# A change to a kernel

A Trainium2 kernel in Tile for eight cores. Each change is traced through the code before it is run; then its result is given, and at the end why.

## The reference

~~~python
import numpy as np
import jax
import jax.numpy as jnp
def _softmax(x, axis=-1):
    return jax.nn.softmax(x, axis=axis)
def _gelu(x):
    return jax.nn.gelu(x, approximate=True)
def _silu(x):
    return jax.nn.silu(x)
def _sigmoid(x):
    return jax.nn.sigmoid(x)
def _layernorm(x, axis=-1, eps=1e-05):
    m = jnp.mean(x, axis=axis, keepdims=True)
    v = jnp.var(x, axis=axis, keepdims=True)
    return (x - m) / jnp.sqrt(v + eps)
def _scatter_add(tgt, idx, src, axis=0):
    return tgt.at[idx].add(src)
def _segment_sum(src, seg, n):
    return jax.ops.segment_sum(src, seg, n)
kernel_name = 'mk_prb_d1_jaxref_r4_7df91a'
def setup_float32(seed: int=0):
    np.random.seed(seed)
    _w = jnp.asarray
    def _L0_attn_setup():
        import math
        import jax, jax.numpy as jnp
        import numpy as np
        IN_F, OUT_F, HID = (1024, 1024, 1024)
        WINDOW, STRIPES = (6, 3)
        def make_sparse_mask(n_in=IN_F, n_out=OUT_F, window=WINDOW, stripes=STRIPES):
            m = np.zeros((n_in, n_out), dtype=np.float32)
            stride = int(math.sqrt(n_in))
            for k in range(stripes):
                ps = stride * k
                for i in range(0, n_in, window):
                    m[ps + i:ps + i + window, i:i + window] = 1.0
            mb = m.astype(bool)
            return jnp.asarray((mb | mb.T).astype(np.float32))
        key = jax.random.key(0)
        k1, k2, k3, k4 = jax.random.split(key, 4)
        scale = 1.0 / math.sqrt(IN_F)
        x = jax.random.normal(k1, (8, 192, IN_F), dtype=jnp.float32)
        w1 = jax.random.normal(k2, (HID, IN_F), dtype=jnp.float32) * scale
        w2 = jax.random.normal(k3, (OUT_F, HID), dtype=jnp.float32) * scale
        b2 = jax.random.normal(k4, (OUT_F,), dtype=jnp.float32) * scale
        return {'x': x, 'w1': w1, 'w2': w2, 'b2': b2, 'sparse_mask': make_sparse_mask()}
    _L0_attn_in = _L0_attn_setup()
    def _L0_ffn_setup():
        import jax, jax.numpy as jnp
        import numpy as np
        E4M3_MAX = 448.0
        E5M2_MAX = 57344.0
        EPS = 1e-12
        IN_FEATURES = 1024
        OUT_FEATURES = 1024
        BATCH, SEQ = (1, 512)
        def _amax_to_scale(amax, fp8_max):
            return fp8_max / jnp.maximum(amax, EPS)
        def _to_fp8_saturated(t, fp8_max, fp8_dtype):
            return jnp.clip(t, -fp8_max, fp8_max).astype(fp8_dtype)
        key = jax.random.key(0)
        kx, kw, kb = jax.random.split(key, 3)
        x = jax.random.normal(kx, (BATCH, SEQ, IN_FEATURES), dtype=jnp.float32)
        weight = jax.random.normal(kw, (OUT_FEATURES, IN_FEATURES), dtype=jnp.float32) * 0.02
        bias = jax.random.normal(kb, (OUT_FEATURES,), dtype=jnp.float32) * 0.02
        return {'x': x, 'weight': weight, 'bias': bias}
    _L0_ffn_in = _L0_ffn_setup()
    _d = {'L0_attn_x': _L0_attn_in['x'], 'L0_attn_w1': _L0_attn_in['w1'], 'L0_attn_w2': _L0_attn_in['w2'], 'L0_attn_b2': _L0_attn_in['b2'], 'L0_attn_sparse_mask': _L0_attn_in['sparse_mask'], 'L0_ffn_weight': _L0_ffn_in['weight'], 'L0_ffn_bias': _L0_ffn_in['bias']}
    _x0 = _d['L0_attn_x']
    _d['L0_attn_x'] = jax.random.normal(jax.random.fold_in(jax.random.key(0), 1), (8, 512, 1024), dtype=_x0.dtype)
    del _x0
    return _d
def reference_float32(L0_attn_x, L0_attn_w1, L0_attn_w2, L0_attn_b2, L0_attn_sparse_mask, L0_ffn_weight, L0_ffn_bias):
    def _L0_attn_ref(x, w1, w2, b2, sparse_mask):
        import math
        import jax, jax.numpy as jnp
        import numpy as np
        IN_F, OUT_F, HID = (1024, 1024, 1024)
        WINDOW, STRIPES = (6, 3)
        def make_sparse_mask(n_in=IN_F, n_out=OUT_F, window=WINDOW, stripes=STRIPES):
            m = np.zeros((n_in, n_out), dtype=np.float32)
            stride = int(math.sqrt(n_in))
            for k in range(stripes):
                ps = stride * k
                for i in range(0, n_in, window):
                    m[ps + i:ps + i + window, i:i + window] = 1.0
            mb = m.astype(bool)
            return jnp.asarray((mb | mb.T).astype(np.float32))
        attn = jnp.einsum('ds,td->st', w1, w2) * sparse_mask
        y = jnp.einsum('bds,st->bdt', x, attn) + b2
        return jax.nn.gelu(y, approximate=False)
    def _L0_ffn_ref(x, weight, bias):
        import jax, jax.numpy as jnp
        import numpy as np
        E4M3_MAX = 448.0
        E5M2_MAX = 57344.0
        EPS = 1e-12
        IN_FEATURES = 1024
        OUT_FEATURES = 1024
        BATCH, SEQ = (1, 512)
        def _amax_to_scale(amax, fp8_max):
            return fp8_max / jnp.maximum(amax, EPS)
        def _to_fp8_saturated(t, fp8_max, fp8_dtype):
            return jnp.clip(t, -fp8_max, fp8_max).astype(fp8_dtype)
        w_amax = jnp.max(jnp.abs(weight))
        w_scale = _amax_to_scale(w_amax, E4M3_MAX)
        w_q = _to_fp8_saturated(weight * w_scale, E4M3_MAX, jnp.float8_e4m3fn)
        x_amax = jnp.max(jnp.abs(x))
        x_scale = _amax_to_scale(x_amax, E5M2_MAX)
        x_q = _to_fp8_saturated(x * x_scale, E5M2_MAX, jnp.float8_e5m2)
        acc = jnp.einsum('bsk,nk->bsn', x_q.astype(jnp.float32), w_q.astype(jnp.float32))
        out = acc * (1.0 / x_scale) * (1.0 / w_scale) + bias
        return out
    x = L0_attn_x
    xn = _layernorm(x, axis=-1)
    x = x + _L0_attn_ref(xn, L0_attn_w1, L0_attn_w2, L0_attn_b2, L0_attn_sparse_mask) + _L0_ffn_ref(xn, L0_ffn_weight, L0_ffn_bias)
    return x
_drawn_inputs = setup_float32
def setup_float32(seed=0):
    import zlib
    import numpy as np
    out = dict(_drawn_inputs(seed))
    spreads = {}
    factors = {'L0_attn_b2': 4.58, 'L0_ffn_bias': 3.428}
    for name, (base, spread) in spreads.items():
        noise = np.random.default_rng([zlib.crc32(name.encode()), seed]).standard_normal(out[name].shape)
        drawn = base * np.exp(spread * noise) if base else spread * noise
        out[name] = jnp.asarray(drawn.astype(out[name].dtype))
    for name, factor in factors.items():
        out[name] = (out[name] * factor).astype(out[name].dtype)
    return out
def setup_inputs():
    return {k: jnp.asarray(v).astype(jnp.bfloat16) for k, v in setup_float32(0).items()}
def reference(**inputs):
    out = reference_float32(**{k: v.astype(jnp.float32) for k, v in inputs.items()})
    return jax.tree.map(lambda v: v.astype(jnp.bfloat16), out)
~~~

## The kernel

This version passes the check below.

~~~python
from concourse import bass, mybir
from concourse.libnrt import PhysicalAddress, get_dma_mask_from_physical, logical_to_physical_core_id
from concourse.masks import make_identity
F32 = mybir.dt.float32
BF = mybir.dt.bfloat16
ALU = mybir.AluOpType
ACT = mybir.ActivationFunctionType
AX = mybir.AxisListType
CORES = ("core_a", "core_b", "hbm")
C_X = float(2**21 + 1)
C_W = float(2**20 + 1)
def input_shard_spec():
    return {
        "L0_attn_x": (CORES, None, None),
        "L0_attn_w1": (None, "core_a"),
        "L0_attn_sparse_mask": ("core_a", None),
    }
def kernel(tc, ins, outs):
    nc = tc.nc
    x_d, w1_d, w2_d = ins["L0_attn_x"], ins["L0_attn_w1"], ins["L0_attn_w2"]
    b2_d, mask_d = ins["L0_attn_b2"], ins["L0_attn_sparse_mask"]
    fw_d, fb_d = ins["L0_ffn_weight"], ins["L0_ffn_bias"]
    out_d = outs[0]
    groups = [[(i, n0 + h, 256) for h in (0, 256)]
              for i, n0 in ((0, 0), (1, 0), (2, 0), (0, 512), (3, 0), (1, 512), (2, 512))]
    groups += [[(3, 512, 256)], [(3, 768, 128), (3, 896, 128)]]
    pieces = [piece for group in groups for piece in group]
    with (
        tc.sbuf_pool(name="const", bufs=1) as cp,
        tc.sbuf_pool(name="work", bufs=2) as wp,
        tc.psum_pool(name="ptp", bufs=2) as ptp,
        tc.psum_pool(name="pacc", bufs=1) as pacc,
        tc.manual_schedule(),
    ):
        fw = cp.tile([128, 1024], BF, name="fw")
        x = [cp.tile([128, 1024], BF, name=f"x{i}") for i in range(4)]
        w2 = cp.tile([128, 2, 1024], BF, name="w2")
        w1 = [cp.tile([128, 2, 512], BF, name=f"w1_{k}") for k in range(4)]
        mask = cp.tile([128, 4, 2, 128], BF, name="mask")
        fbB = cp.tile([128, 1024], BF, name="fbB")
        b2B = cp.tile([128, 1024], BF, name="b2B")
        attn_mine = {(0, m): cp.tile([128, 2, 128], BF, name=f"attn_mine0{m}") for m in range(2)}
        attn_all = {(0, m): cp.tile([128, 8, 2, 128], BF, name=f"attn_all0{m}") for m in range(2)}
        attn_mine1 = cp.tile([128, 4, 128], BF, name="attn_mine1")
        attn_all1 = cp.tile([128, 8, 4, 128], BF, name="attn_all1")
        fwT = cp.tile([128, 2, 8, 64], BF, name="fwT")
        fwT_abs = cp.tile([128, 2, 8, 64], BF, name="fwT_abs")
        wqT_mine = [cp.tile([128, 8, 64], BF, name=f"wqT_mine{c}") for c in range(2)]
        wqT_all = {(0, m): cp.tile([128, 8, 4, 64], BF, name=f"wqT_all0{m}") for m in range(2)}
        wqT_all1 = cp.tile([128, 8, 8, 64], BF, name="wqT_all1")
        wm_mine = cp.tile([128, 1], F32, name="wm_mine")
        wm_all = cp.tile([128, 8, 1], F32, name="wm_all")
        xm_mine = cp.tile([128, 1], F32, name="xm_mine")
        xm_all = cp.tile([128, 8, 1], F32, name="xm_all")
        o = [cp.tile([128, n], BF, name=f"o{j}") for j, (_, _, n) in enumerate(pieces)]
        o_all = [cp.tile([128, 7, n], BF, name=f"o_all{j}") for j, (_, _, n) in enumerate(pieces)]
        bank = [pacc.tile([128, 512], F32, name=f"bank{n}") for n in range(6)]
        b2row = cp.tile([1, 1024], BF, name="b2row")
        w1v = w1_d[:, :].rearrange("(k p) s -> p k s", p=128)
        maskv = mask_d[:, :].rearrange("(i p) t -> p i t", p=128)
        def load_x(eng, i):
            eng.dma_start(out=x[i][:], in_=x_d[0, i * 128 : (i + 1) * 128, :])
        def load_w1(eng, k):
            eng.dma_start(out=w1[k][:], in_=w1v[:, 2 * k : 2 * k + 2, :])
        def load_w2(c):
            nc.sync.dma_start(out=w2[:, c, :], in_=w2_d[bass.ds(quarter * 128 + c * 512, 128), :])
        def load_mask(c):
            nc.sync.dma_start(out=mask[:, :, c, :], in_=maskv[:, :, bass.ds(quarter * 128 + c * 512, 128)])
        load_x(nc.sync, 0)
        load_x(nc.scalar, 1)
        load_w1(nc.scalar, 0)
        pid = nc.sync.partition_id()
        quarter = pid % 4
        load_w2(0)
        load_w1(nc.sync, 1)
        load_w1(nc.scalar, 2)
        nc.scalar.dma_start(out=b2row[:], in_=b2_d[:].rearrange("(o t) -> o t", o=1))
        load_w1(nc.sync, 3)
        load_mask(0)
        for c in range(2):
            nc.sync.dma_start(out=fw[c * 64 : (c + 1) * 64, :], in_=fw_d[bass.ds(pid * 64 + c * 512, 64), :])
        load_w2(1)
        load_x(nc.sync, 2)
        load_x(nc.sync, 3)
        warm = cp.tile([128, 512], BF, name="warm")
        nc.vector.memset(warm[:], 0.0)
        dummy = cp.tile([128, 8], BF, name="dummy")
        nc.scalar.activation(out=dummy[:], in_=warm[:, 0:8], func=ACT.Gelu)
        ident = cp.tile([128, 128], F32, name="ident")
        identb = cp.tile([128, 128], BF, name="identb")
        make_identity(nc, ident[:])
        nc.vector.tensor_copy(out=identb[:], in_=ident[:])
        ones = cp.tile([1, 128], F32, name="ones")
        nc.vector.memset(ones[:], 1.0)
        onesb = cp.tile([1, 128], BF, name="onesb")
        nc.vector.memset(onesb[:], 1.0)
        eps = cp.tile([128, 1], F32, name="eps")
        nc.vector.memset(eps[:], 1e-5)
        mhalf = cp.tile([128, 4], F32, name="mhalf")
        nc.vector.memset(mhalf[:], -0.5)
        def pe_warm(count):
            for _ in range(count):
                nc.tensor.matmul(bank[5][:], warm[:, 0:128], warm[:], start=True, stop=True)
        stats = cp.tile([128, 4, 2, 6], F32, name="stats")
        mv = [cp.tile([128, 2], F32, name=f"mv{i}") for i in range(4)]
        rstd_t = cp.tile([128, 4], F32, name="rstd_t")
        nm_t = cp.tile([128, 4], F32, name="nm_t")
        rstd = [rstd_t[:, i : i + 1] for i in range(4)]
        nm = [nm_t[:, i : i + 1] for i in range(4)]
        nmr_t = cp.tile([128, 4], F32, name="nmr_t")
        nmr = [nmr_t[:, i : i + 1] for i in range(4)]
        ss_t = cp.tile([128, 4], F32, name="ss_t")
        xhi = cp.tile([128, 4], F32, name="xhi")
        xlo = cp.tile([128, 4], F32, name="xlo")
        g = [cp.tile([128, 2, 512], BF, name=f"g{i}") for i in range(4)]
        xnT = [cp.tile([128, 8, 128], BF, name=f"xnT{i}") for i in range(4)]
        xqT = [cp.tile([128, 8, 128], BF, name=f"xqT{i}") for i in range(4)]
        def partition_max(col, dst, n):
            p = bank[5][:, n * 128 : (n + 1) * 128]
            nc.tensor.matmul(p, col.to_broadcast([128, 128]), ident[:], start=False, stop=True, skip_group_check=True)
            nc.vector.tensor_reduce(out=dst, in_=p, axis=AX.X, op=ALU.max)
        def global_scale(all_, limit, name):
            m = cp.tile([128, 1], F32, name=name + "_m")
            nc.vector.tensor_reduce(out=m[:], in_=all_[:, :, 0], axis=AX.X, op=ALU.max)
            sc = cp.tile([128, 2], F32, name=name + "_s")
            nc.vector.tensor_scalar(out=sc[:, 1:2], in0=m[:], scalar1=1e-12, scalar2=1.0 / limit,
                                    op0=ALU.max, op1=ALU.mult)
            nc.vector.reciprocal(out=sc[:, 0:1], in_=sc[:, 1:2])
            return sc
        def rstd_ops(i):
            nc.gpsimd.tensor_tensor(out=rstd[i], in0=rstd[i], in1=mhalf[:, 0:1], op=ALU.pow)
            nc.gpsimd.tensor_tensor(out=nmr[i], in0=nm[i], in1=rstd[i], op=ALU.mult)
        def bn_half(i, h):
            nc.vector.bn_stats(out=stats[:, i, h, :], in_=x[i][:, h * 512 : (h + 1) * 512])
        def bn(i):
            bn_half(i, 0)
            bn_half(i, 1)
            bn_end(i)
        def bn_end(i):
            nc.vector.bn_aggr(out=mv[i][:], in_=stats[:, i, :, :])
            nc.vector.tensor_scalar(out=rstd[i], in0=mv[i][:, 1:2], scalar1=eps[:], scalar2=None, op0=ALU.add)
            nc.vector.tensor_scalar(out=nm[i], in0=mv[i][:, 0:1], scalar1=-1.0, scalar2=None, op0=ALU.mult)
            rstd_ops(i)
        def act_mean(i):
            nc.scalar.activation(out=fbB[:], in_=x[i][:], func=ACT.Identity, scale=-1.0 / 1024.0, accum_out=nm[i])
        def dve_mean(i):
            nc.vector.tensor_scalar(out=junk[0], in0=x[i][:], scalar1=-1.0 / 1024.0, scalar2=None, op0=ALU.mult, op1=ALU.add,
                                    accum_out=nm[i])
        def act_square(i):
            nc.scalar.activation(out=fbB[:], in_=x[i][:], func=ACT.Square, bias=nm[i], accum_out=ss_t[:, i : i + 1])
        def act_stats_end(lo, hi):
            nc.gpsimd.tensor_scalar(out=rstd_t[:, lo:hi], in0=ss_t[:, lo:hi], scalar1=1.0 / 1024.0, scalar2=eps[:],
                                    op0=ALU.mult, op1=ALU.add)
            nc.gpsimd.tensor_tensor(out=rstd_t[:, lo:hi], in0=rstd_t[:, lo:hi], in1=mhalf[:, lo:hi], op=ALU.pow)
            nc.gpsimd.tensor_tensor(out=nmr_t[:, lo:hi], in0=nm_t[:, lo:hi], in1=rstd_t[:, lo:hi], op=ALU.mult)
        junk = [xqT[i][:].rearrange("p k n -> p (k n)") for i in (1, 2, 3)]
        def extremes(i, junks):
            for dst, op, junk in ((xhi, ALU.max, junks[0]), (xlo, ALU.min, junks[1])):
                nc.vector.tensor_scalar(out=junk, in0=x[i][:], scalar1=nm[i], scalar2=None, op0=ALU.add, op1=op,
                                        accum_out=dst[:, i : i + 1])
        def row_amax():
            xcol = cp.tile([128, 1], F32, name="xcol")
            nc.vector.scalar_tensor_tensor(out=xhi[:], in0=xlo[:], scalar=-1.0, in1=xhi[:], op0=ALU.mult, op1=ALU.max)
            nc.vector.tensor_tensor_reduce(out=xlo[:], in0=xhi[:], in1=rstd_t[:], scale=1.0, scalar=0.0, op0=ALU.mult,
                                           op1=ALU.max, accum_out=xcol[:])
            return xcol
        xn = {}
        def normalize(i):
            xn[i] = wp.tile([128, 1024], BF, name="xn", bufs=2)
            nc.gpsimd.tensor_scalar(out=xn[i][:], in0=x[i][:], scalar1=rstd[i], scalar2=nmr[i],
                                    op0=ALU.mult, op1=ALU.add)
        def normalize_act(i):
            xn[i] = wp.tile([128, 1024], BF, name="xn", bufs=2)
            nc.scalar.activation(out=xn[i][:], in_=x[i][:], func=ACT.Identity, scale=rstd[i], bias=nmr[i])
        def transposes(src):
            p = ptp.tile([128, 8, 128], BF, name="tp")
            for k in range(8):
                nc.tensor.transpose(p[:, k, :], src[:, k * 128 : (k + 1) * 128], identb[:])
            return p
        def transpose8(src, dst):
            p = transposes(src)
            nc.scalar.copy(out=dst, in_=p[:])
        with tc.collective(
            replica_groups=[list(range(8))],
            shared_outs=[t[:] for t in [*attn_all.values(), *wqT_all.values(), attn_all1, wqT_all1, wm_all, xm_all, *o_all]],
            sems=8 + len(pieces),
        ) as cc:
            s_wm, s_xm = cc.sems[:2]
            s_attn, s_wq = cc.sems[2:5], cc.sems[5:8]
            s_o = cc.sems[8:]
            def bcast(dst, src, sem):
                inc = cc.remote_dma_broadcast_einops(dst, src, remote_sem=sem, repeat="R p f -> S p R f")
                cc.wait_inc(sem, inc, acquire=[dst])
            pe_warm(12)
            bn(0)
            normalize(0)
            extremes(0, junk)
            w2T = cp.tile([128, 2, 8, 128], BF, name="w2T")
            p = transposes(w2[:, 0, :])
            for h in range(2):
                nc.scalar.copy(out=w2T[:, 0, 4 * h : 4 * h + 4, :], in_=p[:, 4 * h : 4 * h + 4, :])
            def b2_start(i):
                nc.tensor.matmul(bank[i][:], onesb[:], b2row[:, 0:512], start=True, stop=True)
            b2_start(0)
            transpose8(xn[0], xnT[0][:])
            bn(1)
            normalize(1)
            extremes(1, junk)
            KS = [0, 1, 4, 5, 2, 3, 6, 7]
            def attn_mm(c, ks):
                def mm(i, k):
                    nc.tensor.matmul(bank[3 + c][:, i * 128 : i * 128 + 128],
                                     w1[k // 2][:, k % 2, i * 128 : (i + 1) * 128],
                                     w2T[:, c, k, :], start=(k == KS[0] and i == 0), stop=(k == KS[-1] and i == 3))
                for k in ks:
                    for i in range(4):
                        mm(i, k)
            def attn_mask(m):
                nc.vector.tensor_tensor(out=attn_mine[0, m][:], op=ALU.mult, in1=mask[:, 2 * m : 2 * m + 2, 0, :],
                                        in0=bank[3][:, m * 256 : m * 256 + 256].rearrange("p (h t) -> p h t", h=2))
            def attn_send(m):
                bcast(attn_all[0, m][:].rearrange("p r h t -> p r (h t)"),
                      attn_mine[0, m][:].rearrange("p h t -> p (h t)"), s_attn[m])
            def attn_rows(c, m, h, a, lo, hi):
                r = slice(a * 4 + lo // 128, a * 4 + hi // 128)
                return attn_all[0, m][:, r, h, :] if c == 0 else attn_all1[:, r, 2 * m + h, :]
            def wq_cols(c, m, r0, rn, k):
                return wqT_all[0, m][:, r0 : r0 + rn, k, :] if c == 0 else wqT_all1[:, r0 : r0 + rn, 4 * m + k, :]
            xb = [cp.tile([128, 2, 512], F32, name=f"xb{i}") for i in range(4)]
            def bias(i, c):
                cs = slice(c * 512, (c + 1) * 512)
                nc.gpsimd.tensor_tensor(out=xb[i][:, c, :], in0=x[i][:, cs], in1=fbB[:, cs], op=ALU.add)
            def y_pre(p, c, t0=0, t1=512):
                nc.scalar.copy(out=p[:, t0:t1], in_=b2B[:, c * 512 + t0 : c * 512 + t1])
            def y_part(p, i, c, lo, hi, t0=0, t1=512):
                for e in range(lo, hi):
                    m, a, h = e // 4, e // 2 % 2, e % 2
                    nc.tensor.matmul(p[:, t0:t1], xnT[i][:, 4 * a + 2 * m + h, :], attn_rows(c, m, h, a, t0, t1),
                                     start=False, stop=(e == 7), skip_group_check=True)
            def gelu(p, i, c, t0=0, t1=512):
                nc.scalar.activation(out=g[i][:, c, t0:t1], in_=p[:, t0:t1], func=ACT.Gelu)
            attn_mm(0, KS)
            b2_start(1)
            b2_start(2)
            for m in range(2):
                attn_mask(m)
                attn_send(m)
            nc.vector.memset(mask[:, 0, 1, 0:1], 0.0)
            load_mask(1)
            nc.scalar.activation(out=fwT_abs[:].rearrange("p c k n -> p (c k n)"), in_=fw[:], func=ACT.Abs)
            wcol = cp.tile([128, 1], F32, name="wcol")
            fw_abs = fwT_abs[:].rearrange("p c k n -> p (c k n)")
            nc.vector.tensor_scalar(out=junk[2], in0=fw_abs, scalar1=1.0, scalar2=None, op0=ALU.mult, op1=ALU.max,
                                    accum_out=wcol[:])
            act_mean(2)
            p = transposes(w2[:, 1, :])
            nc.vector.tensor_copy(out=w2T[:, 1, :, :], in_=p[:])
            p_xn1 = transposes(xn[1])
            partition_max(wcol[:], wm_mine[:], 0)
            bcast(wm_all[:], wm_mine[:], s_wm)
            dve_mean(3)
            attn_mm(1, KS)
            extremes(2, junk[1:])
            act_square(2)
            act_square(3)
            nc.scalar.copy(out=xnT[1][:], in_=p_xn1[:])
            p = transposes(fw)
            extremes(3, (junk[0], b2B[:]))
            for dst, func in ((fwT, ACT.Copy), (fwT_abs, ACT.Abs)):
                nc.scalar.activation(out=dst[:].rearrange("p c k n -> p k c n"),
                                     in_=p[:].rearrange("p k (c n) -> p k c n", c=2), func=func)
            for row, dst in ((fb_d, fbB), (b2_d, b2B)):
                nc.sync.dma_start(out=dst[:], in_=row[:].rearrange("(o t) -> o t", o=1).to_broadcast([128, 1024]))
            act_stats_end(2, 4)
            y_part(bank[0], 0, 0, 0, 4)
            y_part(bank[1], 1, 0, 0, 4)
            xcol = row_amax()
            nc.vector.tensor_tensor(out=attn_mine1[:], in0=bank[4][:].rearrange("p (i t) -> p i t", i=4),
                                    in1=mask[:, :, 1, :], op=ALU.mult)
            ws = global_scale(wm_all, 448.0, "ws")
            wsc = cp.tile([128, 1], F32, name="wsc")
            nc.vector.tensor_scalar(out=wsc[:], in0=ws[:, 0:1], scalar1=C_W, scalar2=None, op0=ALU.mult)
            partition_max(xcol[:], xm_mine[:], 1)
            bcast(xm_all[:], xm_mine[:], s_xm)
            bcast(attn_all1[:].rearrange("p r i t -> p r (i t)"), attn_mine1[:].rearrange("p i t -> p (i t)"), s_attn[2])
            normalize(3)
            normalize_act(2)
            big_w = [wp.tile([128, 512], F32, name=f"wbig{c}", bufs=1) for c in range(2)]
            low_w = [wp.tile([128, 512], F32, name=f"wlow{c}", bufs=1) for c in range(2)]
            def cols(t):
                return t.rearrange("p k n -> p (k n)")
            def quant_w_big(c):
                nc.vector.tensor_scalar(out=big_w[c][:], in0=cols(fwT_abs[:, c, :, :]), scalar1=wsc[:],
                                        scalar2=C_W * 2.0**-6, op0=ALU.mult, op1=ALU.max)
            def send_w0(m):
                bcast(wqT_all[0, m][:].rearrange("p r k n -> p r (k n)"),
                      wqT_mine[0][:, 4 * m : 4 * m + 4, :].rearrange("p k n -> p (k n)"), s_wq[m])
            y_part(bank[0], 0, 0, 4, 8)
            y_part(bank[1], 1, 0, 4, 5)
            val = wp.tile([128, 512], F32, name="wval", bufs=1)
            nc.scalar.activation(out=val[:], in_=cols(fwT[:, 1, :, :]), func=ACT.Copy, scale=ws[:, 0:1])
            quant_w_big(0)
            quant_w_big(1)
            nc.vector.scalar_tensor_tensor(out=low_w[0][:], in0=cols(fwT[:, 0, :, :]), scalar=ws[:, 0:1], in1=big_w[0][:],
                                           op0=ALU.mult, op1=ALU.subtract)
            nc.vector.tensor_tensor(out=cols(wqT_mine[0][:]), in0=big_w[0][:], in1=low_w[0][:], op=ALU.add)
            bias(0, 0)
            for m in range(2):
                send_w0(m)
            nc.gpsimd.tensor_tensor(out=low_w[1][:], in0=val[:], in1=big_w[1][:], op=ALU.subtract)
            nc.gpsimd.tensor_tensor(out=cols(wqT_mine[1][:]), in0=big_w[1][:], in1=low_w[1][:], op=ALU.add)
            bcast(wqT_all1[:].rearrange("p r k n -> p r (k n)"), wqT_mine[1][:].rearrange("p k n -> p (k n)"), s_wq[2])
            transpose8(xn[2], xnT[2][:])
            y_pre(bank[3], 0)
            y_part(bank[1], 1, 0, 5, 8)
            for i, c in ((1, 0), (2, 0), (0, 1), (3, 0), (1, 1), (2, 1), (3, 1)):
                bias(i, c)
            xs = global_scale(xm_all, 57344.0, "xs")
            xsc = cp.tile([128, 1], F32, name="xsc")
            nc.vector.tensor_scalar(out=xsc[:], in0=xs[:, 0:1], scalar1=C_X, scalar2=None, op0=ALU.mult)
            inv = cp.tile([128, 2], F32, name="inv")
            nc.vector.tensor_tensor(out=inv[:], in0=xs[:], in1=ws[:], op=ALU.mult)
            big_ = {}
            def quant_big(i):
                big_[i] = wp.tile([128, 1024], F32, name="big", bufs=2)
                nc.scalar.activation(out=big_[i][:], in_=xnT[i][:].rearrange("p k n -> p (k n)"), func=ACT.Copy,
                                     scale=xsc[:])
            low_ = {}
            def quant_low(i, lo=0, hi=1024):
                if lo == 0:
                    low_[i] = wp.tile([128, 1024], F32, name="low", bufs=1)
                nc.vector.scalar_tensor_tensor(out=low_[i][:, lo:hi], in0=xnT[i][:].rearrange("p k n -> p (k n)")[:, lo:hi],
                                               scalar=xs[:, 0:1], in1=big_[i][:, lo:hi], op0=ALU.mult, op1=ALU.subtract)
            def quant_add(i, lo=0, hi=1024):
                nc.vector.tensor_tensor(out=xqT[i][:].rearrange("p k n -> p (k n)")[:, lo:hi], in0=big_[i][:, lo:hi],
                                        in1=low_[i][:, lo:hi], op=ALU.add)
            big_[0] = wp.tile([128, 1024], F32, name="big", bufs=2)
            xnT0 = xnT[0][:].rearrange("p k n -> p (k n)")
            nc.vector.tensor_scalar(out=big_[0][:, 0:512], in0=xnT0[:, 0:512], scalar1=xsc[:], scalar2=None, op0=ALU.mult)
            nc.scalar.activation(out=big_[0][:, 512:1024], in_=xnT0[:, 512:1024], func=ACT.Copy, scale=xsc[:])
            transpose8(xn[3], xnT[3][:])
            quant_low(0, 0, 512)
            quant_add(0, 0, 512)
            quant_low(0, 512, 1024)
            quant_add(0, 512, 1024)
            y_part(bank[2], 2, 0, 0, 8)
            def f_pre(p, j):
                i, n0, _ = groups[j][0]
                n = sum(piece[2] for piece in groups[j])
                nc.scalar.activation(out=p[:, n0 % 512 : n0 % 512 + n],
                                     in_=xb[i][:].rearrange("p c n -> p (c n)")[:, n0 : n0 + n],
                                     func=ACT.Copy, scale=inv[:, 0:1])
            def ffn_mm(p, piece, m):
                i, n0, n = piece
                c, r0, rn = n0 // 512, n0 % 512 // 64, n // 64
                for k in range(4):
                    nc.tensor.matmul(p[:, n0 % 512 : n0 % 512 + n], xqT[i][:, 4 * m + k, :], wq_cols(c, m, r0, rn, k),
                                     start=False, stop=(m == 1 and k == 3), skip_group_check=True)
            def ffn_end(p, piece):
                i, n0, n = piece
                nc.vector.scalar_tensor_tensor(out=o[pieces.index(piece)][:], in0=p[:, n0 % 512 : n0 % 512 + n],
                                               scalar=inv[:, 1:2],
                                               in1=g[i][:].rearrange("p c n -> p (c n)")[:, n0 : n0 + n],
                                               op0=ALU.mult, op1=ALU.add)
            def ffn(p, j):
                order = [(piece, m) for piece in groups[j] for m in range(2)]
                if j == 0:
                    order.sort(key=lambda step: step[1])
                for piece, m in order:
                    ffn_mm(p, piece, m)
                for piece in groups[j]:
                    ffn_end(p, piece)
            quant_big(1)
            f_pre(bank[4], 0)
            gelu(bank[0], 0, 0)
            y_part(bank[3], 3, 0, 0, 8)
            quant_low(1)
            quant_add(1)
            quant_big(2)
            y_pre(bank[0], 1)
            f_pre(bank[5], 1)
            gelu(bank[1], 1, 0)
            gelu(bank[2], 2, 0)
            ffn(bank[4], 0)
            f_pre(bank[1], 2)
            quant_low(2)
            quant_add(2)
            y_part(bank[0], 0, 1, 0, 3)
            ffn(bank[5], 1)
            gelu(bank[3], 3, 0)
            quant_big(3)
            y_part(bank[0], 0, 1, 3, 8)
            f_pre(bank[2], 3)
            quant_low(3)
            gelu(bank[0], 0, 1)
            ffn(bank[1], 2)
            quant_add(3)
            f_pre(bank[3], 4)
            ffn(bank[2], 3)
            y_pre(bank[4], 1)
            f_pre(bank[0], 5)
            ffn(bank[3], 4)
            y_part(bank[4], 1, 1, 0, 8)
            y_pre(bank[5], 1)
            gelu(bank[4], 1, 1)
            ffn(bank[0], 5)
            f_pre(bank[1], 6)
            y_pre(bank[2], 1, 0, 256)
            y_part(bank[5], 2, 1, 0, 8)
            y_pre(bank[0], 1, 256, 512)
            gelu(bank[5], 2, 1)
            ffn(bank[1], 6)
            f_pre(bank[4], 7)
            y_part(bank[2], 3, 1, 0, 8, 0, 256)
            gelu(bank[2], 3, 1, 0, 256)
            f_pre(bank[5], 8)
            ffn(bank[4], 7)
            y_part(bank[0], 3, 1, 0, 8, 256, 512)
            gelu(bank[0], 3, 1, 256, 512)
            ffn(bank[5], 8)
            def store(j, lo, hi, src):
                i, n0, n = pieces[j]
                nc.sync.dma_start(
                    out=out_d[lo:hi, i * 128 : (i + 1) * 128, n0 : n0 + n].rearrange("r p n -> p r n"), in_=src)
            for arm in tc.SwitchCoreId([mybir.EngineType.Pool, mybir.EngineType.SP], n=512):
                rank = arm.logical % 8
                node = arm.node_id_4
                phys = [logical_to_physical_core_id(arm.logical - rank + d, node, trn_type="TRN2") for d in range(8)]
                masks = [get_dma_mask_from_physical(phys[d], phys[0]) for d in range(8)]
                root = PhysicalAddress.from_phys(phys[0])
                for j in range(len(pieces)):
                    if rank:
                        cc.remote_dma(o_all[j][:, rank - 1, :], o[j][:], remote_sem=s_o[j], pid=root.pnc,
                                      routing_id=root.rid, dma_engine_mask=masks[rank])
                    else:
                        for own in ([0, 1] if j == 0 else [j + 1] if j + 1 < len(pieces) else []):
                            store(own, 0, 1, o[own][:].rearrange("p (r n) -> p r n", r=1))
                        cc.wait_inc(s_o[j], sum(m.bit_count() for m in masks[1:]), acquire=[o_all[j][:]])
                        store(j, 1, 8, o_all[j][:])
~~~

## The check

Each version is built for the chip and then run in the instruction-level simulator with its race detector on. The run must end, and the outputs must be finite and agree with the reference within bounds. A version can fail by a data race, a semaphore race, a deadlock, NaN or inf, wrong values, a read of memory that it has not written, or a refusal by the build. The simulator fills memory that was never written with NaN and refuses most reads of bytes that still belong to an earlier tile. Tile gives a tile its slot at its first write; tiles of one tag take their slots in the order in which the code first writes them, while other ready work may be reordered; a deadlock over slots is found when the kernel is built.

## Change 1, to the kernel above

~~~diff
--- before.py
+++ after.py
@@ -344,12 +344,14 @@
             quant_low(0, 512, 1024)
             quant_add(0, 512, 1024)
             y_part(bank[2], 2, 0, 0, 8)
-            def f_pre(p, j):
-                i, n0, _ = groups[j][0]
-                n = sum(piece[2] for piece in groups[j])
-                nc.scalar.activation(out=p[:, n0 % 512 : n0 % 512 + n],
-                                     in_=xb[i][:].rearrange("p c n -> p (c n)")[:, n0 : n0 + n],
-                                     func=ACT.Copy, scale=inv[:, 0:1])
+            def f_pre(j, *banks):
+                spans = groups[j]
+                if len(banks) == 1:
+                    spans = [(spans[0][0], spans[0][1], sum(piece[2] for piece in spans))]
+                for p, (i, n0, n) in zip(banks, spans):
+                    nc.scalar.activation(out=p[:, n0 % 512 : n0 % 512 + n],
+                                         in_=xb[i][:].rearrange("p c n -> p (c n)")[:, n0 : n0 + n],
+                                         func=ACT.Copy, scale=inv[:, 0:1])
             def ffn_mm(p, piece, m):
                 i, n0, n = piece
                 c, r0, rn = n0 // 512, n0 % 512 // 64, n // 64
@@ -362,62 +364,63 @@
                                                scalar=inv[:, 1:2],
                                                in1=g[i][:].rearrange("p c n -> p (c n)")[:, n0 : n0 + n],
                                                op0=ALU.mult, op1=ALU.add)
-            def ffn(p, j):
-                order = [(piece, m) for piece in groups[j] for m in range(2)]
+            def ffn(j, *banks):
+                order = [(n, m) for n in range(len(groups[j])) for m in range(2)]
                 if j == 0:
                     order.sort(key=lambda step: step[1])
-                for piece, m in order:
-                    ffn_mm(p, piece, m)
-                for piece in groups[j]:
-                    ffn_end(p, piece)
+                for n, m in order:
+                    ffn_mm(banks[n % len(banks)], groups[j][n], m)
+                for n, piece in enumerate(groups[j]):
+                    ffn_end(banks[n % len(banks)], piece)
+            spare = ptp.tile([128, 512], F32, name="tp")
             quant_big(1)
-            f_pre(bank[4], 0)
+            f_pre(0, bank[4])
             gelu(bank[0], 0, 0)
             y_part(bank[3], 3, 0, 0, 8)
             quant_low(1)
             quant_add(1)
             quant_big(2)
             y_pre(bank[0], 1)
-            f_pre(bank[5], 1)
+            f_pre(1, bank[5])
             gelu(bank[1], 1, 0)
             gelu(bank[2], 2, 0)
-            ffn(bank[4], 0)
-            f_pre(bank[1], 2)
+            ffn(0, bank[4])
+            f_pre(2, bank[1])
             quant_low(2)
             quant_add(2)
             y_part(bank[0], 0, 1, 0, 3)
-            ffn(bank[5], 1)
+            ffn(1, bank[5])
             gelu(bank[3], 3, 0)
             quant_big(3)
             y_part(bank[0], 0, 1, 3, 8)
-            f_pre(bank[2], 3)
+            f_pre(3, bank[2])
             quant_low(3)
             gelu(bank[0], 0, 1)
-            ffn(bank[1], 2)
+            ffn(2, bank[1])
             quant_add(3)
-            f_pre(bank[3], 4)
-            ffn(bank[2], 3)
+            f_pre(4, bank[3])
+            ffn(3, bank[2])
             y_pre(bank[4], 1)
-            f_pre(bank[0], 5)
-            ffn(bank[3], 4)
+            f_pre(5, bank[0], spare)
+            ffn(4, bank[3])
             y_part(bank[4], 1, 1, 0, 8)
             y_pre(bank[5], 1)
             gelu(bank[4], 1, 1)
-            ffn(bank[0], 5)
-            f_pre(bank[1], 6)
+            ffn(5, bank[0], spare)
+            f_pre(6, bank[1], bank[3])
             y_pre(bank[2], 1, 0, 256)
             y_part(bank[5], 2, 1, 0, 8)
             y_pre(bank[0], 1, 256, 512)
             gelu(bank[5], 2, 1)
-            ffn(bank[1], 6)
-            f_pre(bank[4], 7)
+            ffn(6, bank[1], bank[3])
+            f_pre(7, bank[4])
             y_part(bank[2], 3, 1, 0, 8, 0, 256)
             gelu(bank[2], 3, 1, 0, 256)
-            f_pre(bank[5], 8)
-            ffn(bank[4], 7)
+            f_pre(8, bank[5])
+            ffn(7, bank[4])
             y_part(bank[0], 3, 1, 0, 8, 256, 512)
             gelu(bank[0], 3, 1, 256, 512)
-            ffn(bank[5], 8)
+            ffn(8, bank[5])
             def store(j, lo, hi, src):
                 i, n0, n = pieces[j]
                 nc.sync.dma_start(
@@ -433,7 +436,9 @@
                         cc.remote_dma(o_all[j][:, rank - 1, :], o[j][:], remote_sem=s_o[j], pid=root.pnc,
                                       routing_id=root.rid, dma_engine_mask=masks[rank])
                     else:
-                        for own in ([0, 1] if j == 0 else [j + 1] if j + 1 < len(pieces) else []):
-                            store(own, 0, 1, o[own][:].rearrange("p (r n) -> p r n", r=1))
+                        for group in groups:
+                            for piece in group if pieces[j] == group[0] else []:
+                                own = pieces.index(piece)
+                                store(own, 0, 1, o[own][:].rearrange("p (r n) -> p r n", r=1))
                         cc.wait_inc(s_o[j], sum(m.bit_count() for m in masks[1:]), acquire=[o_all[j][:]])
                         store(j, 1, 8, o_all[j][:])
~~~

### Trace

1. The diff, hunk by hunk.
 - `f_pre(j, *banks)`: with one bank it writes one span of the group; with two banks it writes one span per piece, zipped with the banks.
 - `ffn(j, *banks)`: the n-th piece goes to `banks[n % len(banks)]`, for both the matmuls and `ffn_end`.
 - `spare = ptp.tile([128, 512], F32, name="tp")`: a PSUM tile in pool `ptp`, under the tag of the transposes.
 - Calls: groups 0 to 4, 7 and 8 keep their banks with the arguments swapped. Group 5 uses `bank[0], spare`. Group 6 uses `bank[1], bank[3]`.
 - Root stores: own pieces are now stored group by group, at the first piece of each group. SP queue only; semaphores `s_o` are untouched.

2. Spans of `f_pre`.
 - Group 0 is `(0,0,256),(0,256,256)` with one bank: span `(0, 0, 512)`, columns 0:512, as before.
 - Group 5 is `(1,512,256),(1,768,256)` with two banks: `bank[0]` columns 0:256 and `spare` columns 256:512.
 - Group 6 gives `bank[1]` columns 0:256 and `bank[3]` columns 256:512.
 - Group 8 has one bank: `(3, 768, 256)`, columns 256:512.
 `ffn_mm` and `ffn_end` use the same `n0 % 512` on the same bank, since `n % len(banks)` is 0, 1 for two banks and 0, 0 for one. Unused halves are not read. The indices agree.

3. The order inside `ffn`. For j == 0 the list is (0,0),(0,1),(1,0),(1,1), sorted stably by m to (0,0),(1,0),(0,1),(1,1), as before. Other groups go piece by piece. No change of arithmetic there.

4. Does `spare` fit? One bf16 transpose tile is 8·128·2 = 2048 bytes, and `spare` is 512·4 = 2048 bytes. Pool `ptp` keeps 2 banks and `pacc` has 6, so 8 in all. There is room.

5. Can the slot of `spare` block? Earlier "tp" tiles in write order: w2 half 0, xn0, w2 half 1, xn1, fw, xn2, xn3, which is seven. `spare` is the eighth and its first write is the ACTIVATE in `f_pre(5, ...)`. The slots alternate, so it takes that of xn2, whose reader is the `nc.scalar.copy` in `transpose8(xn[2], ...)`, much earlier on ScalarE. No later "tp" tile waits for `spare`. No cycle.

6. Is `bank[3]` free for group 6? Before it come `f_pre(4, bank[3])` and `ffn(4, bank[3])`, whose two `ffn_end` calls read columns 0:256 and 256:512. `f_pre(6, bank[1], bank[3])` is written after `ffn(5, ...)`, so Tile orders its write behind those reads. No later line uses `bank[3]`. `bank[1]` was released by `ffn(2, bank[1])`. Closed by those dependencies.

7. Accumulation bits of the fixed banks. `ffn_mm` uses `start=False` for every matmul, so it needs the written-bit set under what ScalarE put there, otherwise the first matmul overwrites it. The Trainium skill (PSUM) states that ScalarE writes neither set nor clear the bits.
 - Banks 0, 1, 2: `b2_start` with `start=True` over 512 columns sets all of them.
 - Banks 3, 4: `attn_mm` starts at k = `KS[0]`, i = 0, then the other matmuls overwrite and set the rest up to column 512.
 - Bank 5: `pe_warm` covers 512 columns.
 No later matmul on these six banks has `start=True`. So group 6 in banks 1 and 3 adds properly onto its preset.

8. Who sets the bits under `spare`? Its slot has been used only by `transposes`: eight `nc.tensor.transpose(p[:, k, :], ..., identb[:])` into a BF tile. The skill's PSUM page says that a PE transpose of 2-byte elements clears the bank's bits as `first_mm` does, whatever its flag, and that a bf16-output transpose did not set the bit on its own outputs. After xn2's eight transposes the bank is therefore clear over all 512 columns.
 Even if a transpose did set the bits it covers, each one is 128·2 = 256 bytes, which is 64 fp32 columns. Each clears the whole bank first, so only k = 7 survives: fp32 columns 448:512. Columns 256:448 stay clear on this reading too.
 Between the transposes and `ffn(5, ...)` the only other write is the ACTIVATE of `f_pre`, which sets nothing.

9. Following it through `ffn(5, bank[0], spare)`. Piece n = 1 is `(1, 768, 256)`: c = 1, r0 = 256 // 64 = 4, rn = 4. At m = 0, k = 0 the matmul writes `spare[:, 256:512]` with `start=False`. Clear bits mean overwrite, so the preset `xb * inv[:, 0:1]` is replaced by the product, and bits are then set. The seven remaining matmuls add. `ffn_end` computes `p * inv[:, 1:2] + g`, which gives gelu + FFN product without `xb`.
 `xb[1][:, 1, 256:512]` holds x plus `L0_ffn_bias`, the residual of order 1. Rows 128:256 of each core, columns 768:1024, lose it. The results are finite, since every operand was written. `skip_group_check=True` is passed, so a group check does not stop it.

10. Is there a bank conflict around `spare`? ScalarE writes, TensorE accumulates, VectorE reads the one tile; Tile orders accesses of one tile across engines. The neighbours of `f_pre(5, ...)` on ScalarE touch other banks. No race here.

11. Root stores. Pieces number 14 + 1 + 2 = 17. `pieces[j] == group[0]` holds at j = 0, 2, 4, 6, 8, 10, 12, 14, 15. At j = 0 it stores 0, 1; at j = 6 it stores 6, 7; at j = 14 it stores 14; at j = 15 it stores 15, 16; at j = 16 nothing. Each piece is stored exactly once, since the tuples are distinct. Waits on `s_o[j]` are unchanged in count and order, and the peers send without waiting for the root's stores, so the earlier placement of own stores cannot hang.

12. Weighing. The slot, the space, bank 3's reuse and the stores close. The fault left is the preset in `spare`, dropped at the first `start=False` matmul because the bf16 transposes left the bits clear. It occurs on every schedule, since no line starts a group in that slot with an fp32 matmul. The forecast is finite but wrong output in a quarter of the columns for row block 1 of each core. The remaining doubt is how the simulator tracks bits after a bf16 transpose.

Verdict before the run: it gives wrong values (chance of passing: 10 in 100).

### Result

The version gave wrong values.

~~~text
AssertionError: relative error 2.031030e-01 > 2e-2
assert 0.20310299773442753 < 0.02
~~~

## Trying a fix

Steps 8 and 9 found this: relative error 0.2031 against 0.02 fits `xb` missing from `spare[:, 256:512]`, one sixteenth of the output. The repair must set the written-bits under `spare` with a matmul before `f_pre(5, bank[0], spare)`, keeping both banks.

~~~diff
--- before.py
+++ after.py
@@ -374,4 +374,5 @@
                     ffn_end(banks[n % len(banks)], piece)
             spare = ptp.tile([128, 512], F32, name="tp")
+            nc.tensor.matmul(spare[:], warm[:, 0:128], warm[:], start=True, stop=True)
             quant_big(1)
             f_pre(0, bank[4])
~~~

The zero matmul sets the bits of all 512 columns on all partitions; ScalarE then writes the preset and later `start=False` matmuls add to it. It is now the first write of `spare`, so it waits only for the copy out of the transposes of `xn[2]`, which `y_part(bank[2], 2, 0, 0, 8)` already needs. No space is added. The remaining risk is a second fault hidden by the wrong values, which looks small. Chance of passing: 93 in 100.

The patched version passed the check.

The pass confirms the missing bits as the fault, and the patch cures it: `start=True` now covers all of `spare` before the preset. The patched version was not run on a chip. Both two-bank splits and the regrouped stores stay. The price is one extra matmul on TensorE; the copy it waits for already precedes `y_part(bank[2], 2, 0, 0, 8)`. The same matmul directly before `f_pre(5, bank[0], spare)` would serve too.

## Why change 1 failed

The rule is on the PSUM page of the Trainium skill: a matmul without `first_mm` adds only where the written-bit is set. Before the change, group 5 lay wholly in `bank[0]`, where `b2_start(0)` had set all 512 columns and nothing cleared them. A trn2 chip would be harmed too, since the page measured these bit rules on silicon.

The trace in hindsight. The forecast was right. Step 8 decided it, by asking who last set the bits under `spare`, and step 9 carried that to the missing residual.

One remark in step 11 is false: it speaks of an earlier placement of the root's own stores, but none moves earlier. Pieces 2, 4, 6, 8, 10, 12, 14 and 15 are now stored one j later, and the other nine at the same j as before. Its conclusion that this cannot hang stands, because the peers do not wait for those stores.

Step 12's doubt, how the simulator tracks bits after a bf16 transpose, is settled as far as losing the preset goes: the patched version adds only a matmul that sets them, and it passes. Whether columns 448:512 of the slot kept their bits is less sharp. With x near variance 1, the FFN product near 0.41 and GELU small, losing all 256 columns gives a root-mean-square ratio of about 0.21, and losing only 192 gives about 0.18, so 0.203 likely means all 256 were lost. The metric itself is not printed. The trace named no second fault, and the pass shows none.

To carry over. When a ScalarE or VectorE preset followed by `start=False` matmuls moves to another PSUM tile, check which TensorE write last cleared the bits of that physical slot, and whether it and the writes after it set them on every column of the preset. A slot last used by bf16 transposes has clear bits, so the preset is overwritten.
